# A change to a kernel

A Trainium2 kernel in raw Bass. Each change is traced through the code before it is run; then its result is given, and at the end why.

## The inputs

From the reference program:

~~~python
kernel_name = 'mk_prb_d1_jaxref_r4_4902b3'
_drawn_inputs = setup_inputs
def setup_inputs(seed: int=0):
    np.random.seed(seed)
    _w = jnp.asarray
    def _L0_attn_setup():
        import jax, jax.numpy as jnp
        import numpy as np
        DIM = 256
        H = 16
        HD = DIM // H // 2
        LAMBDA_INIT = 0.8 - 0.6 * float(np.exp(-0.3 * 0))
        EPS = 1e-05
        def _rms_norm(x, w, eps):
            return x * jax.lax.rsqrt(jnp.mean(jnp.square(x), axis=-1, keepdims=True) + eps) * w
        key = jax.random.key(seed)
        ks = jax.random.split(key, 9)
        B, N = (4, 1024)
        return {'x': jax.random.normal(ks[0], (B, N, DIM), jnp.float32), 'w_qkv': jax.random.normal(ks[1], (3 * DIM, DIM), jnp.float32) * 0.02, 'w_proj': jax.random.normal(ks[2], (DIM, DIM), jnp.float32) * 0.02, 'b_proj': jnp.zeros((DIM,), jnp.float32), 'lambda_q1': jax.random.normal(ks[3], (HD,), jnp.float32) * 0.1, 'lambda_k1': jax.random.normal(ks[4], (HD,), jnp.float32) * 0.1, 'lambda_q2': jax.random.normal(ks[5], (HD,), jnp.float32) * 0.1, 'lambda_k2': jax.random.normal(ks[6], (HD,), jnp.float32) * 0.1, 'sub_norm_w': jnp.ones((2 * HD,), jnp.float32)}
    _L0_attn_in = _L0_attn_setup()
    def _L0_ffn_setup():
        import jax, jax.numpy as jnp
        import numpy as np
        B, S, D, E, F = (4, 512, 256, 8, 1024)
        key = jax.random.key(seed)
        k0, k1, k2, k3 = jax.random.split(key, 4)
        x = jax.random.normal(k0, (B, S, D), dtype=jnp.float32)
        wg = jax.random.normal(k1, (D, E), dtype=jnp.float32) * 0.02
        w_gate = jax.random.normal(k2, (E, D, F), dtype=jnp.float32) * 0.02
        w_down = jax.random.normal(k3, (E, F, D), dtype=jnp.float32) * 0.02
        return {'x': x, 'wg': wg, 'w_gate': w_gate, 'w_down': w_down}
    _L0_ffn_in = _L0_ffn_setup()
    _d = {'L0_attn_x': _L0_attn_in['x'], 'L0_attn_w_qkv': _L0_attn_in['w_qkv'], 'L0_attn_w_proj': _L0_attn_in['w_proj'], 'L0_attn_b_proj': _L0_attn_in['b_proj'], 'L0_attn_lambda_q1': _L0_attn_in['lambda_q1'], 'L0_attn_lambda_k1': _L0_attn_in['lambda_k1'], 'L0_attn_lambda_q2': _L0_attn_in['lambda_q2'], 'L0_attn_lambda_k2': _L0_attn_in['lambda_k2'], 'L0_attn_sub_norm_w': _L0_attn_in['sub_norm_w'], 'L0_ffn_wg': _L0_ffn_in['wg'], 'L0_ffn_w_gate': _L0_ffn_in['w_gate'], 'L0_ffn_w_down': _L0_ffn_in['w_down']}
    _x0 = _d['L0_attn_x']
    _d['L0_attn_x'] = jax.random.normal(jax.random.fold_in(jax.random.key(seed), 1), (4, 1024, 256), dtype=_x0.dtype)
    del _x0
    return _d
def setup_inputs(seed=0):
    import zlib
    import numpy as np
    out = dict(_drawn_inputs(seed))
    spreads = {'L0_attn_b_proj': (0.0, 0.1), 'L0_attn_sub_norm_w': (1.0, 0.2)}
    factors = {'L0_attn_lambda_q1': 64.0,
     'L0_attn_lambda_k1': 64.0,
     'L0_attn_lambda_q2': 8.0,
     'L0_attn_lambda_k2': 8.0}
    for name, (base, spread) in spreads.items():
        noise = np.random.default_rng([zlib.crc32(name.encode()), seed]).standard_normal(out[name].shape)
        drawn = base * np.exp(spread * noise) if base else spread * noise
        out[name] = jnp.asarray(drawn.astype(out[name].dtype))
    for name, factor in factors.items():
        out[name] = (out[name] * factor).astype(out[name].dtype)
    return out
~~~

## The kernel

This version passes the check below. Parts that the changes do not touch are left out, as marked.

~~~python
from contextlib import ExitStack
import numpy as np
import concourse.bass as bass
from concourse import mybir
P = 128
F32 = mybir.dt.float32
F32R = mybir.dt.float32r
BF16 = mybir.dt.bfloat16
I32 = mybir.dt.int32
ALU = mybir.AluOpType
ACT = mybir.ActivationFunctionType
AX = mybir.AxisListType
B, N, D = 4, 1024, 256
H, HD = 16, 8
VW = 2 * HD
T = B * N
NT = T // P
TB = N // P
KC = D // P
E, F = 8, 1024
C = 2 * T // E
FC = F // P
G = B * H
NTERM = 6
STACK = NTERM * HD
NEG = 2
SLOTS = 4
PSLOTS = 8
PV_FIRST, PV_LAST = 9, 37
TURN_AT = 5
INVERT_AT = 7
# ... lines 32 to 37 stand in the diff
STEPS = 2 * KG
NO_MAXIMUM_AT = (1, 5, 6, 12, 16, 21, 25, 30)
HALVES = STEPS - len(NO_MAXIMUM_AT)
VP = VW + 1
QUAD = 32
LAMBDA_INIT = 0.8 - 0.6 * float(np.exp(-0.3 * 0))
EPS = 1e-5
SCALE = float(HD) ** -0.5
# ... lines 46 to 54 left out
NPART = 3
PARTS = 3
TILES = E * C // P
GROUP = 8
BETWEEN = 18
# ... lines 60 to 62 left out
HIGH_AT = (10, 11)
GATES_AT, GELU_AT = 12, 13
HEAD_AT = 5
FIRST_CODE = 134 * 2 ** 7
TO_INTEGER = 3.0 * 2.0 ** 22
RUNS = ((0, 3, 0), (3, 2, 1), (5, 1, 2))
HEAD_DMAS = 2 * 2 * len(RUNS)
# ... lines 70 to 75 stand in the diff
        def sb(name, shape, dt):
            return ctx.enter_context(nc.sbuf_tensor(name, shape, dt))
        def sem(name):
            return ctx.enter_context(nc.semaphore(name))
        q_stack = nc.dram_tensor("q_stack", (NPART, G, 2, HD, N), BF16, kind="Internal").ap()
        k_stack = nc.dram_tensor("k_stack", (NPART, G, 2, HD, N), BF16, kind="Internal").ap()
        full_stack = nc.dram_tensor("full_stack", (G, FULL, 2, N), BF16, kind="Internal").ap()
        v_heads = nc.dram_tensor("v_heads", (G, P, TB, VP), F32, kind="Internal").ap()
        token_rows = nc.dram_tensor("token_rows", (T, D), F32, kind="Internal").ap()
        expert_rows = nc.dram_tensor("expert_rows", (E * C, D), F32, kind="Internal").ap()
        SLAB_X, SLAB_T, SLAB_V, SLAB_R = NT * D, KC * T, 2 * W_PART + 2 * H * TB * VP, 3 * 4 * CH
        slab_at = -(-nc.sbuf_base // 32) * 32
        sb("slab", [P, SLAB_X + SLAB_T + SLAB_V + SLAB_R], F32)
        def at(name, columns, first):
            return nc.alloc_sbuf_tensor_at(name, [P, columns], F32, offset=slab_at + 4 * first)
        def rounded_at(name, columns, first):
            return nc.alloc_sbuf_tensor_at(name, [P, columns], F32R, offset=slab_at + 4 * first)
        arena_x = at("arena_x", SLAB_X, 0)
        arena_t = at("arena_t", SLAB_T, SLAB_X)
        arena_v = at("arena_v", SLAB_V, SLAB_X + SLAB_T)
        arena_r = at("arena_r", SLAB_R, SLAB_X + SLAB_T + SLAB_V)
        arena_q = sb("arena_q", [P, 5 * N], F32)
        qk_ring = sb("qk_ring", [P, MAX_SLOTS, 2, N], BF16)
        later_slots = arena_q[:, :].bitcast(BF16).rearrange("p (k i n) -> p k i n", k=5, i=2)
        v_ring = sb("v_ring", [P, SLOTS, 2, TB, VP], F32)
        slabs_r = arena_r[:, :].rearrange("p (a n) -> p a n", a=3)
        xn = arena_x[:, :].rearrange("p (t d) -> p t d", t=NT)
        acc = xn
# ... lines 104 to 107 left out
        V_STAGE = H * TB * VP
        v_stage = [slab[:, first:first + V_STAGE].rearrange("p (h t w) -> p h t w", h=H, t=TB)
                   for slab, first in ((arena_v, 2 * W_PART), (arena_v, 2 * W_PART + V_STAGE), (arena_r, 4 * CH))]
        w_ring = [arena[:, 0:4 * W_PART].rearrange("p (w i n) -> p w i n", w=2, i=2) for arena in (arena_v, arena_x)]
        w_parts = [rounded_at(f"w_parts{s}", 4 * W_PART, first)[:, :].rearrange("p (w i n) -> p w i n", w=2, i=2)
                   for s, first in ((0, SLAB_X + SLAB_T), (1, 0))]
        gate_parts = [w_parts[s][:, 0].rearrange("p i (k f) -> p i k f", k=KC) for s in range(2)]
        down_parts = [w_parts[s][:, 1].rearrange("p i (f d) -> p i f d", f=FC) for s in range(2)]
        att = arena_v[:, 0:G * TB * VW].rearrange("p (t g w) -> p t g w", t=TB, g=G)
        att_rows = arena_v[:, 0:G * TB * VW].rearrange("p (t n) -> p t n", t=TB)
        parts = arena_q[:, 0:PARTS * 3 * N // 2].bitcast(BF16).rearrange("p (s c n) -> p s c n", s=PARTS, c=3)
        rest = sb("rest", [P, 2, N], F32)
        w_qk = sb("w_qk", [P, KC, 2 * D], F32)
        max_qk = [qk_ring[:, k] for k in range(MAX_SLOTS)]
        score_qk = [later_slots[:, k] for k in range(SCORE_SLOTS)]
        w_v_router = sb("w_v_router", [P, KC, D + E], F32)
# ... lines 124 to 126 left out
        lam_in = sb("lam_in", [P, 4, HD], F32)
        lam_prod = sb("lam_prod", [P, 2, HD], F32)
# ... lines 129 to 134 left out
        before = sb("before", [P, P], BF16)
        ones_bf = sb("ones_bf", [P, N], BF16)
# ... lines 137 to 141 left out
        logits = sb("logits", [P, NT, E], F32)
        lg_work = sb("lg_work", [P, NT, E], F32)
        lg_rest = sb("lg_rest", [P, NT, E], F32)
        expert_m8 = sb("expert_m8", [P, E], F32)
# ... lines 146 to 148 left out
        mask = sb("mask", [P, 2, NT, E], F32)
        mask_bf = sb("mask_bf", [P, 2, NT, E], BF16)
        earlier = sb("earlier", [P, 2, NT + 1, E], BF16)
# ... lines 152 to 157 left out
        slot = sb("slot", [P, 2, NT], F32)
# ... lines 159 to 172 left out
        row_half = sb("row_half", [P, 2, 2, 2 * TB], F32)
        row_neg = sb("row_neg", [P, 2, 2 * TB], F32)
        neg_parts = sb("neg_parts", [P, 2, 2, NEG, TB], BF16)
        neg_blocks = sb("neg_blocks", [P, 2, QUAD], BF16)
        neg_halves = neg_parts[:].rearrange("p k s a t -> p k (s a t)").rearrange("p k (a u) -> p k a u", a=NEG)
        o_turned_sb = sb("o_turned_sb", [P, 2, TB, QUAD], F32)
        inv_sum = sb("inv_sum", [P, 2, TB], F32)
        o_scaled = sb("o_scaled", [P, 2, TB, VW], F32)
        o_head = sb("o_head", [P, TB, VW], F32)
        o_square = sb("o_square", [P, TB, VW], F32)
        gathered = sb("gathered", [P, 2, 2, D], F32)
        sq_sum = sb("sq_sum", [P, G * TB], F32)
# ... lines 185 to 253 left out
        max_in = [sem(f"max_in{i}") for i in range(MAX_SLOTS)]
        score_in = [sem(f"score_in{i}") for i in range(SCORE_SLOTS)]
        v_in = [sem(f"v_in{i}") for i in range(SLOTS)]
        ones_set = sem("ones_set")
        neg_in = [sem(f"neg_in{i}") for i in range(MAX_SLOTS)]
        full_out = [sem(f"full_out{i}") for i in range(MAX_SLOTS)]
# ... lines 260 to 266 left out
        st_psum = sem("st_psum")
        exp_done = sem("exp_done")
        pv_done = sem("pv_done")
        o_cleared = sem("o_cleared")
        o_turned = sem("o_turned")
        inv_ready = sem("inv_ready")
        lam_applied = sem("lam_applied")
        scaled_ready = sem("scaled_ready")
        o_summed = sem("o_summed")
        att_ready = sem("att_ready")
        sq_step = sem("sq_step")
        x_again = sem("x_again")
        gather_in = [sem(f"gather_in{i}") for i in range(2)]
        acc_ready = sem("acc_ready")
        sq_ready = sem("sq_ready")
        xb_ready = sem("xb_ready")
        estimated = sem("estimated")
        root_step = sem("root_step")
        normed = sem("normed")
        ot_psum = sem("ot_psum")
        ot_copied = sem("ot_copied")
        ot_ready = sem("ot_ready")
# ... lines 289 to 292 left out
        x_tiles = x.rearrange("b (t p) d -> p (b t) d", p=P)
        out_tiles = out.rearrange("b (t p) d -> p (b t) d", p=P)
        N_SMALL = 4
        ROOT_HEADS = ((0, H), (H, 2 * H), (2 * H, 3 * H), (3 * H, G - 4), (G - 4, G))
# ... lines 297 to 301 left out
        LN_CHUNK = 8
        LATE_HALVES = 2 * (2 * TB * G - EARLY)
        halves_before = [min(LATE_HALVES, HALVES * (step // STEPS) + step % STEPS - sum(k < step % STEPS for k in NO_MAXIMUM_AT))
                         for step in range(STEPS * G + 1)]
        join_steps = [next(step for step in range(STEPS * G + 1) if halves_before[step] >= 2 * 2 * TB * (h + 1 - EARLY_HEADS))
                      for h in range(G)]
        def pv_step(kg):
            return PV_FIRST + kg * (PV_LAST - PV_FIRST) // (KG - 1)
        def half_at(g, i):
            step = STEPS * g + i
# ... lines 312 to 315 left out
        def neg_turn_step(h):
            return join_step(h) + (30 if h < G - 4 else 16)
        def invert_step(g):
            return STEPS * (g + 1) + INVERT_AT
        def join_chunk(h):
            return (2 * TB * h + 2 * TB - 1) // BETWEEN + 1
        def store_step(h):
            return neg_turn_step(h) // STEPS + 1
        def score_load_step(h):
            return max(h - SCORE_SLOTS + 1, store_step(h) if h in late_heads else 0)
# ... lines 326 to 332 stand in the diff
            return 2 * ((n + 1) % 3)
        def rows_bank(n):
            return ROWS_BANK if n > 0 else FIRST_ROWS_BANK
        late_heads = range(next(h for h in range(G) if join_chunk(h) >= 2 * E), G)
        def from_first(eng, s, value):
            if not isinstance(value, int) or value > 0:
                eng.wait_ge(s, value)
        def root_columns(k):
            return slice(TB * ROOT_HEADS[k][0], TB * ROOT_HEADS[k][1])
# ... lines 342 to 345 left out
        def half_of(n):
            g, j = divmod(n, STEPS)
# ... lines 348 to 356 left out
        def _(sp):
            w_columns = w_qkv_t.rearrange("(k p) n -> p k n", p=P)
            sp.dma_start(w_v_router[:, :, D:D + E], wg.rearrange("(k p) e -> p k e", p=P)).then_inc(w_v_in, 16)
            for i in range(NT // LN_CHUNK):
                tiles = slice(LN_CHUNK * i, LN_CHUNK * (i + 1))
                if i >= 2:
                    sp.wait_ge(x_in[i - 2], 16)
                sp.dma_start(xn[:, tiles, :], x_tiles[:, tiles, :]).then_inc(x_in[i], 16)
# ... lines 365 to 373 left out
            def store_rows(b):
                sp.wait_ge(xn_ready, TB * (b + 1))
                sp.dma_start(token_rows[b * N:(b + 1) * N, :].rearrange("(t p) d -> p t d", p=P),
                             xn[:, b * TB:(b + 1) * TB, :]).then_inc(xn_out, 16)
            def store_v(b):
                sp.wait_ge(v_copied, TB * (b + 1))
                sp.dma_start(v_heads[b * H:(b + 1) * H].rearrange("h p t w -> p h (t w)"),
                             v_stage[b % 3].rearrange("p h t w -> p h (t w)")).then_inc(v_out[b % 3], 16)
            for b in range(B - 1):
                store_rows(b)
            store_v(0)
            store_rows(B - 1)
# ... lines 386 to 419 stand in the diff
                if g < EARLY_HEADS:
                    for s in range(2):
                        rows = max_qk[k][HALF * s + STACK:HALF * s + SROWS, 0, :].rearrange("r (t b i) -> r t b i", b=P // QUAD, i=QUAD)
                        for b in range(P // QUAD):
                            first = QUAD * b + NEG * TB * s
                            sp.dma_start(rows[:, :, b, :], neg_blocks[first:first + NEG * TB, g % 2, :]).then_inc(neg_in[k], 16)
                else:
                    for b in range(P // QUAD):
# ... lines 428 to 437 stand in the diff
                return rows[bass.ds(n * CH, CH), :].rearrange("(t p) d -> p t d", p=P)
            for b in range(B):
                for m in range(4):
                    n = 4 * b + m
                    stack = q_stack if m < 2 else k_stack
                    g0 = b * H + (m % 2) * (H // 2)
                    sp.wait_ge(parts_ready, n + 1)
                    sp.dma_start(stack[:, g0:g0 + H // 2].rearrange("j g s d n -> (g s d) j n"), parts[:, n % PARTS]).then_inc(parts_out[n % PARTS], 16)
                    if n == 2:
                        sp.wait_ge(v_out[0], 32)
                        for s in (1, 2):
                            sp.wait_ge(v_out[s], 16)
                        load_down(0, 0)
                    if n == HEAD_AT:
                        sp.wait_ge(ones_set, 1)
# ... lines 453 to 459 stand in the diff
            load_gate(1, 1)
            load_down(1, 1)
            def expert_step(n):
                e, s = n // 2, n % 2
                if n + 1 < MAX_SLOTS:
                    load_for_max(n + 1)
                for h in range(late_heads.start):
                    if join_chunk(h) + 1 == n:
# ... lines 468 to 476 stand in the diff
                sp.wait_ge(down_copied, 4 * n + 4)
                sp.dma_start(chunk(expert_rows, n), rows_out[:, s]).then_inc(rows_stored[s], 16)
                if s == 1 and e + 2 < E:
                    sp.wait_ge(down_psum, 4 * n + 4)
                    load_gate(e + 2, e % 2)
# ... lines 482 to 510 stand in the diff
                sp.wait_ge(y_ready, t + OUT_TILES)
                sp.dma_start(out_tiles[:, t:t + OUT_TILES, :], acc[:, t:t + OUT_TILES, :]).then_inc(stored, 16)
            sp.wait_ge(stored, 16 * NT // OUT_TILES)
        @block.gpsimd
        def _(pool):
            nc.gpsimd.memset(zeros, 0.0).then_inc(consts, 1)
            nc.gpsimd.memset(ones_bf[:], 1.0).then_inc(consts, 1)
# ... lines 518 to 524 left out
            nc.gpsimd.iota(expert_m8[:], pattern=[[1, E]], base=-E, channel_multiplier=0,
# ... lines 526 to 535 left out
            for k in range(MAX_SLOTS):
                nc.gpsimd.memset(max_qk[k], 1.0).then_inc(ones_set, 1)
# ... lines 538 to 545 left out
            pool.wait_ge(xn_out, 16 * B)
# ... lines 547 to 553 left out
            for s in range(PARTS):
                pool.wait_ge(parts_out[s], stored_by(4 * B - 1, s))
            pool.wait_ge(qk_psum, 4 * B)
            def scale_heads(g):
                pool.wait_ge(inv_ready, g + 1)
                nc.gpsimd.tensor_tensor(inv_sum[:], inv_sum[:], half_factor[:].unsqueeze(2).broadcast_to([P, 2, TB]),
                                        ALU.mult).then_inc(lam_applied, 1)
                pool.wait_ge(lam_applied, g + 1)
                nc.gpsimd.tensor_tensor(o_scaled[:], o_turned_sb[:, :, :, 0:VW],
                                        inv_sum[:].unsqueeze(3).broadcast_to([P, 2, TB, VW]), ALU.mult).then_inc(scaled_ready, 1)
# ... lines 564 to 568 left out
            def square_sums(g):
# ... lines 570 to 574 left out
                w, n = VW // 2, 1
                while w > 1:
                    pool.wait_ge(sq_step, 4 * g + n)
                    nc.gpsimd.tensor_tensor(o_square[:, :, 0:w], o_square[:, :, 0:w], o_square[:, :, w:2 * w],
                                            ALU.add).then_inc(sq_step, 1)
                    w, n = w // 2, n + 1
                pool.wait_ge(sq_step, 4 * g + n)
# ... lines 582 to 589 stand in the diff
                    for s in range(2):
                        pool.wait_ge(rows_stored[s], 16 * E)
                if t >= 2:
                    pool.wait_ge(acc_ready, 2 * (t - 1))
                nc.gpsimd.indirect_dma_start(
                    out=gathered[:, t % 2, c, :], out_offset=None, in_=expert_rows,
                    in_offset=bass.IndirectOffsetOnAxis(ap=slot_i[:, c, t:t + 1], axis=0)).then_inc(gather_in[t % 2], 16)
            def combine(u):
# ... lines 598 to 601 left out
                for c in range(2):
# ... lines 603 to 607 left out
                    nc.gpsimd.tensor_tensor(acc[:, u, :], acc[:, u, :], gathered[:, u % 2, c, :],
# ... lines 609 to 624 left out
            def normalize_heads(k):
                first, last = ROOT_HEADS[k]
                heads = att[:, :, first:last, :]
                factors = inv_rms[:, root_columns(k)].rearrange("p (h t) -> p t h", h=last - first)
                pool.wait_ge(root_step, ROOT_STEPS * (k + 1))
                nc.gpsimd.tensor_tensor(heads, heads, factors.unsqueeze(3).broadcast_to([P, TB, last - first, VW]),
# ... lines 631 to 636 left out
            def neg_split(g):
                whole, one = row_neg[:, g % 2, :], ones_bf[:, 0:2 * TB]
# ... lines 639 to 657 left out
            for n in range(2 * E):
                hidden_low(n, 0)
                hidden_low(n, 1)
                for h in range(late_heads.start):
                    if join_chunk(h) == n:
# ... lines 663 to 665 left out
                if n // 2 + 1 < E:
                    next_weights_low(n)
                if n + 2 < 2 * E:
                    find_rows(n + 2)
            for g in range(G):
                for h in late_heads:
                    if (g == 0 or invert_step(g - 1) < join_step(h)) and join_step(h) <= invert_step(g):
                        neg_split(h)
                if g + 1 in ROOT_AT:
                    refine_root(ROOT_AT.index(g + 1))
                    normalize_heads(ROOT_AT.index(g + 1))
# ... lines 677 to 690 left out
        def _(act):
            def deviation(i):
                tiles = slice(LN_CHUNK * i, LN_CHUNK * (i + 1))
                act.wait_ge(var_ready, i + 1)
                nc.scalar.activation(std[:, tiles], mean_var[:, tiles, 1], ACT.Sqrt).then_inc(std_ready, 1)
            def copy_v(n):
                act.wait_ge(v_psum, n + 1)
                b, t = n // TB, n % TB
# ... lines 699 to 701 left out
                nc.scalar.copy(logits[:, n, :], banks[:, 4 + n % 4, D:D + E]).then_inc(v_copied, 1)
# ... lines 703 to 729 left out
            def first_weights_high(which, loaded):
                act.wait_ge(loaded[0], 16)
# ... lines 732 to 734 left out
            for n in range(4 * B):
# ... lines 736 to 738 left out
                if n + 1 < 4 * B:
# ... lines 740 to 752 left out
            def next_weights_high(n):
                s, which = 1 - n // 2 % 2, n % 2
                loaded = gate_in if which == 0 else down_in
                act.wait_ge(loaded[s], 16 * (n // 4) + 16 * (1 + n // 2 % 2))
                nc.scalar.copy(w_parts[s][:, which, HI], w_ring[s][:, which, LO]).then_inc(w_high, 1)
            for n in range(2 * E):
                for f in range(FC):
# ... lines 760 to 763 left out
                    if n == 0 and f == 1:
                        middle(4 * B - 1)
                if n // 2 + 1 < E:
                    next_weights_high(n)
                if n + 1 < 2 * E:
# ... lines 769 to 771 left out
            def attention_step(g):
                for i in range(STEPS):
                    kg, qh = divmod(i, 2)
                    if qh == 0 and KG * g + kg >= PSLOTS:
                        act.wait_ge(pv_done, KG * g + kg - PSLOTS + 1)
                    act.wait_ge(st_psum, STEPS * g + i + 1)
                    nc.scalar.activation(probs[:, kg % PSLOTS, qh, :], banks[:, st_bank(STEPS * g + i), :],
                                         ACT.Exp).then_inc(exp_done, 1)
            for g in range(G):
                attention_step(g)
# ... lines 782 to 787 left out
        def _(dve):
# ... lines 789 to 793 left out
            def mean_variance(i):
                dve.wait_ge(x_in[i], 16)
                tiles = range(LN_CHUNK * i, LN_CHUNK * (i + 1))
                for t in tiles:
                    last = nc.vector.bn_stats(stats[:, t, :], xn[:, t, :])
                link(last)
                for t in tiles:
                    last = nc.vector.bn_aggr(mean_var[:, t, :], stats[:, t, :])
                link(last)
                var = mean_var[:, LN_CHUNK * i:LN_CHUNK * (i + 1), 1]
                nc.vector.tensor_scalar(var, var, EPS, None, ALU.add).then_inc(var_ready, 1)
            def normalize(i):
                tiles = slice(LN_CHUNK * i, LN_CHUNK * (i + 1))
                dve.wait_ge(std_ready, i + 1)
                link(nc.vector.reciprocal(rstd[:, tiles], std[:, tiles]))
# ... lines 809 to 823 left out
            def over_experts(ap, tiles):
                return ap.unsqueeze(2).broadcast_to([P, tiles, E])
            m8 = expert_m8[:].unsqueeze(1).broadcast_to([P, GROUP, E])
            def choose(c, lg, tiles):
                work = lg_work[:, tiles, :]
                link(nc.vector.tensor_reduce(top[:, c, tiles], lg, AX.X, ALU.max))
                link(nc.vector.tensor_tensor(work, lg, over_experts(top[:, c, tiles], GROUP), ALU.is_equal))
                link(nc.vector.tensor_tensor(work, work, m8, ALU.mult))
                link(nc.vector.tensor_reduce(choice_m8[:, c, tiles], work, AX.X, ALU.min))
                link(nc.vector.tensor_tensor(mask[:, c, tiles, :], m8, over_experts(choice_m8[:, c, tiles], GROUP), ALU.is_equal))
            for i in range(NT // GROUP):
                tiles = slice(GROUP * i, GROUP * (i + 1))
                dve.wait_ge(v_copied, GROUP * (i + 1))
                choose(0, logits[:, tiles, :], tiles)
                link(nc.vector.scalar_tensor_tensor(out=lg_rest[:, tiles, :], in0=mask[:, 0, tiles, :], scalar=-3.0e38,
                                                    in1=logits[:, tiles, :], op0=ALU.mult, op1=ALU.add))
                choose(1, lg_rest[:, tiles, :], tiles)
                link(nc.vector.tensor_copy(mask_bf[:, :, tiles, :], mask[:, :, tiles, :]))
                for t in range(GROUP * i, GROUP * (i + 1)):
                    last = nc.vector.tensor_tensor(earlier[:, :, t + 1, :], earlier[:, :, t, :], mask_bf[:, :, t, :], ALU.add)
                    if t + 1 < NT:
                        link(last)
            last.then_inc(mask_ready, 1)
# ... lines 847 to 858 left out
            def find_slots():
# ... lines 860 to 864 left out
                link(nc.vector.tensor_scalar(slot[:], choice_m8[:], float(E), float(C), ALU.add, ALU.mult))
                link(nc.vector.tensor_tensor(slot[:], slot[:], loc[:], ALU.add))
                nc.vector.tensor_copy(slot_i[:], slot[:])
                link(nc.vector.tensor_scalar(slot_tile[:], slot[:], 0.5 - P / 2, 1.0 / P, ALU.add, ALU.mult))
                link(nc.vector.tensor_scalar(slot_tile[:], slot_tile[:], TO_INTEGER, None, ALU.add))
                link(nc.vector.tensor_scalar(slot_tile[:], slot_tile[:], TO_INTEGER, None, ALU.subtract))
                nc.vector.scalar_tensor_tensor(out=low_bf[:], in0=slot_tile[:], scalar=-float(P), in1=slot[:],
# ... lines 872 to 874 left out
            def over(ap, rows):
                return ap[:].rearrange("p c t -> p (c t)").unsqueeze(1).broadcast_to([P, rows, 2 * NT])
            HALF_S, QUARTER = TILES // 2, P // 4
            def tile_is(h):
                rows = slice(h * HALF_S, (h + 1) * HALF_S)
                nc.vector.tensor_tensor(tile_side[:, rows, :], numbers[:, rows.start + 1:rows.stop + 1, :], over(tile_bf, HALF_S),
                                        ALU.is_equal).then_inc(sides_ready, 1)
            def tile_tokens(h):
                rows = slice(h * HALF_S, (h + 1) * HALF_S)
                dve.wait_ge(code_step, 6)
                dve.wait_ge(sides_ready, 6)
                nc.vector.tensor_tensor(tile_side[:, rows, :], tile_side[:, rows, :], over(token_code, HALF_S),
                                        ALU.mult).then_inc(sides_ready, 1)
            def low_is(q):
                rows = slice(q * QUARTER, (q + 1) * QUARTER)
                nc.vector.tensor_tensor(low_side[:, rows, :], numbers[:, rows, :], over(low_bf, QUARTER),
# ... lines 891 to 905 left out
            for n in range(4 * B):
# ... lines 907 to 923 left out
                if n + 1 < 4 * B:
# ... lines 925 to 943 left out
            def smax(m):
                g, j = divmod(m, 2 * TB)
# ... lines 946 to 951 left out
            def half_max(n):
                g, u, h = half_of(n)
                dve.wait_ge(half_psum, n + 1)
                if n % STEPS == 0:
# ... lines 956 to 958 left out
            def neg_join(g):
                if g < EARLY_HEADS:
                    dve.wait_ge(smax_done, 2 * TB * (g + 1))
                else:
                    dve.wait_ge(half_done, STEPS * (g + 1 - EARLY_HEADS))
# ... lines 964 to 967 left out
            def neg_turn(g):
                dve.wait_ge(neg_ready, 2 * g + 2)
                if g >= 2:
                    dve.wait_ge(neg_in[(g - 2) % MAX_SLOTS], neg_landed(g - 2))
# ... lines 972 to 977 left out
            def expert_step(n):
                e, s = n // 2, n % 2
                first = BETWEEN * n
                for h in range(late_heads.start):
                    if join_chunk(h) == n:
                        neg_join(h)
                for j in range(3):
                    smax(first + j)
                if n == 0:
                    split_low(4 * B - 1)
                for j in range(3, 6):
                    smax(first + j)
                for h in range(late_heads.start):
                    if join_chunk(h) == n:
                        neg_turn(h)
                for j in range(6, 12):
                    smax(first + j)
                if n + 1 < 2 * E:
# ... lines 996 to 999 left out
                for j in range(12, 15):
                    smax(first + j)
                down_sum(n, 1)
                down_sum(n, 2)
                for j in range(15, 18):
                    smax(first + j)
# ... lines 1006 to 1008 left out
            for n in range(2 * E):
                expert_step(n)
            dve.wait_ge(down_copied, 8 * E)
            nc.vector.memset(o_columns(), 0.0).then_inc(o_cleared, 1)
            def o_turn(g):
                dve.wait_ge(pv_done, KG * (g + 1))
                from_first(dve, scaled_ready, g)
# ... lines 1016 to 1026 left out
            def add_projected(t):
                dve.wait_ge(acc_ready, 2 * t + 2)
                dve.wait_ge(y_psum, t + 1)
                nc.vector.tensor_tensor(acc[:, t, :], banks[:, Y_BANKS[t % 3], 0:D], acc[:, t, :], ALU.add).then_inc(y_ready, 1)
            def attention_step(g):
                for i in range(STEPS):
                    for h in late_heads:
                        if join_step(h) == STEPS * g + i:
                            neg_join(h)
                    n = half_at(g, i)
                    if n is not None:
                        half_max(n)
                    if i == TURN_AT and g > 0:
                        o_turn(g - 1)
                    if i == INVERT_AT and g > 0:
                        o_invert(g - 1)
                    if g in ROOT_AT and i == 8:
                        estimate_root(ROOT_AT.index(g))
                    for h in late_heads:
                        if neg_turn_step(h) == STEPS * g + i:
                            neg_turn(h)
            for g in range(G):
                attention_step(g)
# ... lines 1050 to 1053 left out
            for t in range(NT + LEAD):
                if t == 0:
                    o_turn(G - 1)
                if t < NT:
                    tile_low(t)
                if t == 0:
                    o_invert(G - 1)
# ... lines 1061 to 1065 left out
        def _(pe):
            pe.wait_ge(consts, 4)
            def v_and_logits(quad):
                for n in range(4 * quad, 4 * quad + 4):
                    if n >= 4:
                        pe.wait_ge(v_copied, n - 3)
                    for c in range(KC):
                        mm = pe.matmul(banks[:, 4 + n % 4, 0:D + E], xn_t[:, c, n * P:(n + 1) * P], w_v_router[:, c, :],
# ... lines 1074 to 1090 left out
            def count_earlier():
# ... lines 1092 to 1095 left out
                pe.matmul(counts[:, NT * E:2 * NT * E], ones_bf[:, 0:P], earlier[:, 0, NT, :].unsqueeze(1).broadcast_to([P, NT, E]),
# ... lines 1097 to 1103 left out
            def turn_rows(n):
                s = n % 2
                pe.wait_ge(rows_in_s[s], 64 * (n // 2 + 1))
                from_first(pe, rows_t_ready, 2 * n)
# ... lines 1108 to 1111 left out
            def qk_tokens(b, c, half):
                return xn_t[:, c, b * N + half * CH:b * N + (half + 1) * CH]
            def q_tokens(b, c, half):
                return xn_t[:, c, b * N:(b + 1) * N].rearrange("p (t q i) -> p q t i", t=TB, q=P // QUAD)[:, 2 * half:2 * half + 2]
            pe.wait_ge(w_qk_in, 16)
            for n in range(4 * B):
# ... lines 1118 to 1122 left out
                for half in range(2):
                    for c in range(KC):
                        mm = pe.matmul(banks[:, qk_bank(n) + half, :], w_qk[:, c, m * P:(m + 1) * P],
                                       qk_tokens(b, c, half) if m >= 2 else q_tokens(b, c, half),
# ... lines 1127 to 1134 left out
            def expert_smax(n, j):
                m = BETWEEN * n + j
                g = m // (2 * TB)
                if m % (2 * TB) == 0:
                    pe.wait_ge(max_in[g % MAX_SLOTS], HEAD_DMAS * 16 * (g // MAX_SLOTS + 1))
                if j == 2:
                    from_first(pe, down_copied, 4 * n)
                elif j == 12:
                    pe.wait_ge(gelu_done, FC * (n + 1) + 2)
                elif j == 14:
                    if n + 1 < 2 * E:
# ... lines 1146 to 1148 left out
                else:
                    from_first(pe, smax_done, first_of_bank(m))
# ... lines 1151 to 1154 left out
            def smax_matmuls(m):
                g, j = divmod(m, 2 * TB)
                qt, h = j // 2, j % 2
                for s in range(2):
                    rows = slice(HALF * s, HALF * s + STACK)
                    mm = pe.matmul(banks[:, smax_bank(m) + s, :], max_qk[g % MAX_SLOTS][rows, 0, qt * P:(qt + 1) * P],
                                   max_qk[g % MAX_SLOTS][rows, 1, h * CH:(h + 1) * CH], start=True, stop=True)
                mm.then_inc(smax_psum, 1)
            def half_scores(n):
                g, u, h = half_of(n)
                if n % STEPS == 0:
                    pe.wait_ge(max_in[g % MAX_SLOTS], HEAD_DMAS * 16 * (g // MAX_SLOTS + 1))
                if n >= len(HALF_BANKS):
                    pe.wait_ge(half_done, n - len(HALF_BANKS) + 1)
                for c in range(2):
                    for s in range(2):
                        rows = slice(HALF * s, HALF * s + STACK)
                        column = HALF * (1 - s) + QUAD * c
                        mm = pe.matmul(banks[column:column + QUAD, half_bank(n), :],
                                       max_qk[g % MAX_SLOTS][rows, 0, KEYS * u + QUAD * c:KEYS * u + QUAD * (c + 1)],
                                       max_qk[g % MAX_SLOTS][rows, 1, h * CH:(h + 1) * CH], start=True, stop=True)
                mm.then_inc(half_psum, 1)
            def scores_t(g, kg, qh):
                i = 2 * kg + qh
                pe.wait_ge(exp_done, STEPS * g + i + 1)
                for c in range(2):
                    for s in range(2):
                        rows = slice(HALF * s, HALF * s + SROWS)
                        column = HALF * s + QUAD * c
                        mm = pe.matmul(banks[column:column + QUAD, st_bank(STEPS * g + i), :],
                                       score_qk[g % SCORE_SLOTS][rows, 1, KEYS * kg + QUAD * c:KEYS * kg + QUAD * (c + 1)],
                                       score_qk[g % SCORE_SLOTS][rows, 0, qh * CH:(qh + 1) * CH], start=True, stop=True)
                mm.then_inc(st_psum, 1)
            def pv(g, kg):
                if kg == 0:
                    from_first(pe, o_turned, g)
                    pe.wait_ge(v_in[g % SLOTS], 32 * (g // SLOTS + 1))
                pe.wait_ge(exp_done, STEPS * g + 2 * kg + 2 + len(ST_BANKS))
                for c in range(4):
                    columns = slice(c % 2 * CH // 2, (c % 2 + 1) * CH // 2)
                    for s in range(2):
                        rows = slice(KEYS * s, KEYS * (s + 1))
                        mm = pe.matmul(o_columns()[QUAD * c:QUAD * c + VP, s, :], v_ring[rows, g % SLOTS, kg % 2, kg // 2, :],
                                       probs[rows, kg % PSLOTS, c // 2, columns], start=(kg == 0), stop=(kg == KG - 1),
                                       skip_group_check=True)
                mm.then_inc(pv_done, 1)
            def down_tile(n, f, t):
# ... lines 1202 to 1207 left out
                tokens = slice(t * P, (t + 1) * P)
# ... lines 1209 to 1214 left out
            def expert_step(n):
                e = n // 2
                if n % 2 == 0:
                    if e == 0:
                        pe.wait_ge(rest_ready, 4 * B - 1)
# ... lines 1220 to 1225 left out
                for f in range(FC):
# ... lines 1227 to 1232 left out
                    if n == 0 and f == 0:
                        pe.wait_ge(rest_ready, 4 * B)
# ... lines 1235 to 1246 left out
                if n + 1 < 2 * E:
# ... lines 1248 to 1270 left out
            for n in range(2 * E):
                expert_step(n)
            pe.wait_ge(down_copied, 8 * E)
            pe.wait_ge(o_cleared, 1)
            def pv_before(g, i):
                for kg in range(KG):
                    if g > 0 and pv_step(kg) == STEPS + i:
                        pv(g - 1, kg)
                for kg in range(KG):
                    if pv_step(kg) == i:
                        pv(g, kg)
            def turn_tile(t):
                if t == 0:
                    pe.wait_ge(half_done, LATE_HALVES)
                pe.wait_ge(normed, t // TB + 1 if t < NT - TB else len(ROOT_HEADS))
                if t >= OT_SLOTS:
                    pe.wait_ge(ot_ready, t - OT_SLOTS + 1)
                for c in range(KC):
                    mm = pe.transpose(banks[:, OT_TURN_BANK + t % OT_SLOTS, c * P:(c + 1) * P],
                                      att_rows[:, t % TB, t // TB * D + c * P:t // TB * D + (c + 1) * P], ident[:])
                mm.then_inc(ot_psum, 1)
            def project_tile(t, c):
                if c == 0:
                    if t == 0:
                        pe.wait_ge(proj_split, 2)
                        pe.wait_ge(o_turned, G)
                    pe.wait_ge(ot_ready, t + 1)
                    if t >= 3:
                        pe.wait_ge(y_ready, t - 2)
                for i, (o, w) in enumerate(TERMS):
                    mm = pe.matmul(banks[:, Y_BANKS[t % 3], 0:D], o_parts[:, t % OT_SLOTS, o, c, :], proj_parts[:, w, c, :],
                                   start=(c == 0 and i == 0), stop=(c == KC - 1 and i == len(TERMS) - 1))
# ... lines 1303 to 1309 stand in the diff
                    scores_t(g, kg, qh)
                    n = half_at(g, i)
                    if n is not None:
                        half_scores(n)
            for g in range(G):
                attention_step(g)
            for kg in range(KG):
                if pv_step(kg) >= STEPS:
                    pv(G - 1, kg)
# ... lines 1319 to 1324 left out
def kernel(L0_attn_x, L0_attn_w_qkv, L0_attn_w_proj, L0_attn_b_proj, L0_attn_lambda_q1, L0_attn_lambda_k1,
# ... lines 1326 to 1330 left out
    arrays = {
# ... lines 1332 to 1334 left out
        "b_proj": np.broadcast_to(np.asarray(L0_attn_b_proj), (P, D)),
        "lambdas": np.broadcast_to(lambdas, (P, 4 * HD)),
# ... lines 1337 to 1346 left out
    args["out"] = nc.dram_tensor("y_out_dram", (B, N, D), F32, kind="ExternalOutput").ap()
# ... lines 1348 to 1350 left out
~~~

## The check

Each version is built for the chip and then run in the instruction-level simulator with its race detector on. The run must end, and the outputs must be finite and agree with the reference within bounds. A version can fail by a data race, a semaphore race, a deadlock, NaN or inf, wrong values, a read of memory that it has not written, or a refusal by the build. The simulator fills memory that was never written with NaN and refuses most reads of bytes that still belong to an earlier tile.

## Change 1, to the kernel above

~~~diff
--- before.py
+++ after.py
@@ -32,6 +32,7 @@
 MAX_SLOTS = 4
 SCORE_SLOTS = 3
 EARLY_HEADS = 18
+PHASES = 8
 EARLY = 2 * 8 * EARLY_HEADS
 KEYS = 64
 KG = N // KEYS
@@ -70,6 +71,8 @@
 HALF = 64
 SROWS = STACK + NEG
 FULL = HALF + SROWS
+PIECES = ((0, 25), (25, SROWS), (HALF, HALF + 25), (HALF + 25, FULL))
+X_PIECES = 16
 def build_program(nc, x, w_qkv_t, w_proj_t, b_proj, lambdas, norm_w, wg, w_gate, w_down, out):
     ctx = ExitStack()
     with ctx:
@@ -326,7 +329,7 @@
         def neg_landed(h):
             return 16 * sum(8 if k < EARLY_HEADS else 4 for k in range(h % MAX_SLOTS, h + 1, MAX_SLOTS))
         def full_landed(h):
-            return 16 * (h // MAX_SLOTS + 1)
+            return 16 * len(PIECES) * (h // MAX_SLOTS + 1)
         def stored_by(n, s):
             return 16 * ((n - s) // PARTS + 1)
         def qk_bank(n):
@@ -386,34 +389,39 @@
             load_gate(0, 0)
             for b in range(1, B):
                 store_v(b)
-            def load_plane(slot, loaded, g, s, plane):
-                for at, terms, part in RUNS:
-                    row = HALF * s + at * HD
-                    to = slot[row:row + terms * HD, plane, :]
-                    if plane == 0:
-                        rows = q_stack[part:part + 1, g, s].broadcast_to([terms, HD, N])
-                    else:
-                        rows = k_stack[0:terms, g, s]
-                    sp.dma_start(to, rows).then_inc(loaded, 16)
-            def load_for_max(g):
-                k = g % MAX_SLOTS
+            def load_run(g, s, plane, run):
+                at, terms, part = RUNS[run]
+                row = HALF * s + at * HD
+                to = max_qk[g % MAX_SLOTS][row:row + terms * HD, plane, :]
+                if plane == 0:
+                    rows = q_stack[part:part + 1, g, s].broadcast_to([terms, HD, N])
+                else:
+                    rows = k_stack[0:terms, g, s]
+                sp.dma_start(to, rows).then_inc(max_in[g % MAX_SLOTS], 16)
+            def load_plane(g, s, plane):
+                for run in range(len(RUNS)):
+                    load_run(g, s, plane, run)
+            def free_for_max(g):
                 if g < MAX_SLOTS:
                     sp.wait_ge(ones_set, g + 1)
                 else:
-                    sp.wait_ge(full_out[k], full_landed(g - MAX_SLOTS))
+                    sp.wait_ge(full_out[g % MAX_SLOTS], full_landed(g - MAX_SLOTS))
+            def load_for_max(g):
+                free_for_max(g)
                 for s in range(2):
                     for plane in range(2):
-                        load_plane(max_qk[k], max_in[k], g, s, plane)
-            def load_for_scores(g):
+                        load_plane(g, s, plane)
+            def load_score_piece(g, piece):
                 k = g % SCORE_SLOTS
-                sp.wait_ge(full_out[g % MAX_SLOTS], full_landed(g))
-                if g >= SCORE_SLOTS:
-                    sp.wait_ge(st_psum, STEPS * (g - SCORE_SLOTS + 1))
-                sp.dma_start(score_qk[k][0:FULL], full_stack[g]).then_inc(score_in[k], 16)
-            def load_v(g):
-                for s in range(2):
-                    sp.dma_start(v_ring[KEYS * s:KEYS * (s + 1), g % SLOTS].rearrange("k i t w -> k i (t w)"),
-                                 v_heads[g].rearrange("(i k) t w -> k i (t w)", i=2)).then_inc(v_in[g % SLOTS], 16)
+                first, last = PIECES[piece]
+                if piece == 0:
+                    sp.wait_ge(full_out[g % MAX_SLOTS], full_landed(g))
+                    if g >= SCORE_SLOTS:
+                        sp.wait_ge(st_psum, STEPS * (g - SCORE_SLOTS + 1))
+                sp.dma_start(score_qk[k][first:last], full_stack[g, first:last]).then_inc(score_in[k], 16)
+            def load_v_half(g, s):
+                sp.dma_start(v_ring[KEYS * s:KEYS * (s + 1), g % SLOTS].rearrange("k i t w -> k i (t w)"),
+                             v_heads[g].rearrange("(i k) t w -> k i (t w)", i=2)).then_inc(v_in[g % SLOTS], 16)
             def neg_rows_in(g):
                 k = g % MAX_SLOTS
                 sp.wait_ge(neg_turned, g + 1)
@@ -428,10 +436,12 @@
                         first = HALF * (1 - b // 2) + STACK
                         rows = max_qk[k][first:first + NEG, 0, :].rearrange("r (u b i) -> r u b i", b=2, i=QUAD)
                         sp.dma_start(rows[:, :, b % 2, :], neg_blocks[QUAD * b:QUAD * (b + 1), g % 2, :]).then_inc(neg_in[k], 16)
-            def store_full(g):
+            def store_piece(g, piece):
                 k = g % MAX_SLOTS
-                sp.wait_ge(neg_in[k], neg_landed(g))
-                sp.dma_start(full_stack[g], max_qk[k][0:FULL]).then_inc(full_out[k], 16)
+                first, last = PIECES[piece]
+                if piece == 0:
+                    sp.wait_ge(neg_in[k], neg_landed(g))
+                sp.dma_start(full_stack[g, first:last], max_qk[k][first:last]).then_inc(full_out[k], 16)
             def load_down(e, s):
                 sp.dma_start(w_ring[s][:, 1, LO].rearrange("p (f d) -> p f d", f=FC), w_down[bass.ds(e, 1)].rearrange("e (k p) d -> p (e k) d", p=P)).then_inc(down_in[s], 16)
             def chunk(rows, n):
@@ -453,7 +463,7 @@
                         for s in (0, 2):
                             sp.wait_ge(parts_out[s], stored_by(s, s))
                     if HEAD_AT <= n < HEAD_AT + 4:
-                        load_plane(max_qk[0], max_in[0], 0, (n - HEAD_AT) // 2, (n - HEAD_AT) % 2)
+                        load_plane(0, (n - HEAD_AT) // 2, (n - HEAD_AT) % 2)
             for s in range(PARTS):
                 sp.wait_ge(parts_out[s], stored_by(4 * B - 1, s))
             sp.wait_ge(map_psum, 1)
@@ -468,9 +478,11 @@
                         load_for_max(h + MAX_SLOTS)
                 for h in range(SCORE_SLOTS):
                     if join_chunk(h) + 2 == n:
-                        load_for_scores(h)
+                        for piece in range(len(PIECES)):
+                            load_score_piece(h, piece)
                 if n < SLOTS:
-                    load_v(n)
+                    for half in range(2):
+                        load_v_half(n, half)
                 for h in range(late_heads.start):
                     if join_chunk(h) == n:
                         neg_rows_in(h)
@@ -482,29 +494,57 @@
                     load_down(e + 2, e % 2)
                 for h in range(late_heads.start):
                     if join_chunk(h) == n:
-                        store_full(h)
+                        for piece in range(len(PIECES)):
+                            store_piece(h, piece)
             for n in range(2 * E):
                 expert_step(n)
-            sp.dma_start(acc, x_tiles).then_inc(x_again, 16)
-            def attention_step(g):
+            X_TILES = NT // X_PIECES
+            def load_x(j):
+                tiles = slice(X_TILES * j, X_TILES * (j + 1))
+                sp.dma_start(acc[:, tiles, :], x_tiles[:, tiles, :]).then_inc(x_again, 16)
+            def max_runs(g, h, phase, phases):
+                runs = [(s, plane, run) for s in range(2) for plane in range(2) for run in range(len(RUNS))]
+                share = len(runs) // len(phases)
+                at = phases.index(phase)
+                if at == 0:
+                    free_for_max(h)
+                for s, plane, run in runs[share * at:share * (at + 1)]:
+                    load_run(h, s, plane, run)
+            def attention_phase(g, phase):
+                from_first(sp, st_psum, STEPS * g + STEPS // PHASES * phase)
                 for h in late_heads:
+                    if neg_turn_step(h) // STEPS + 1 == g and phase == 0:
+                        neg_rows_in(h)
                     if store_step(h) == g:
-                        store_full(h)
-                for h in range(late_heads.start):
-                    if g == 0 and join_chunk(h) + 1 >= 2 * E:
-                        load_for_max(h + MAX_SLOTS)
+                        if h < G - 4 and 1 <= phase <= 4:
+                            store_piece(h, phase - 1)
+                        if h >= G - 4 and phase == 1:
+                            for piece in range(len(PIECES)):
+                                store_piece(h, piece)
                 for h in range(SCORE_SLOTS, G):
                     if score_load_step(h) == g:
-                        load_for_scores(h)
+                        if h < G - 4 and phase >= 4:
+                            load_score_piece(h, phase - 4)
+                        if h >= G - 4 and phase in (4, 5):
+                            for piece in range(2 * (phase - 4), 2 * (phase - 3)):
+                                load_score_piece(h, piece)
                 if 1 <= g <= G - SLOTS:
-                    sp.wait_ge(pv_done, KG * g)
-                    load_v(g - 1 + SLOTS)
+                    if phase == 2:
+                        sp.wait_ge(pv_done, KG * g)
+                        load_v_half(g - 1 + SLOTS, 0)
+                    if phase == 3:
+                        load_v_half(g - 1 + SLOTS, 1)
+                for h in range(late_heads.start):
+                    if g == 0 and join_chunk(h) + 1 >= 2 * E and phase < 4:
+                        max_runs(g, h + MAX_SLOTS, phase, (0, 1, 2, 3))
                 for h in late_heads:
-                    if store_step(h) == g and h + MAX_SLOTS < G:
-                        load_for_max(h + MAX_SLOTS)
-                for h in late_heads:
-                    if neg_turn_step(h) // STEPS == g:
-                        neg_rows_in(h)
+                    if store_step(h) == g and h + MAX_SLOTS < G and phase >= 5:
+                        max_runs(g, h + MAX_SLOTS, phase, (5, 6, 7))
+                if phase == 0 and g < X_PIECES:
+                    load_x(g)
+            def attention_step(g):
+                for phase in range(PHASES):
+                    attention_phase(g, phase)
             for g in range(G):
                 attention_step(g)
             for t in range(0, NT, OUT_TILES):
@@ -582,8 +622,8 @@
                 nc.gpsimd.tensor_tensor(sq_sum[:, TB * g:TB * (g + 1)], o_square[:, :, 0], o_square[:, :, 1],
                                         ALU.add).then_inc(sq_ready, 1)
             def add_bias(t):
-                if t == 0:
-                    pool.wait_ge(x_again, 16)
+                if t % (NT // X_PIECES) == 0:
+                    pool.wait_ge(x_again, 16 * (t // (NT // X_PIECES) + 1))
                 nc.gpsimd.tensor_tensor(acc[:, t, :], acc[:, t, :], b_sb[:], ALU.add).then_inc(xb_ready, 1)
             def gather(t, c):
                 if t == 0 and c == 0:
@@ -1303,7 +1343,7 @@
                 if c == KC - 1:
                     mm.then_inc(y_psum, 1)
             def attention_step(g):
-                pe.wait_ge(score_in[g % SCORE_SLOTS], 16 * (g // SCORE_SLOTS + 1))
+                pe.wait_ge(score_in[g % SCORE_SLOTS], 16 * len(PIECES) * (g // SCORE_SLOTS + 1))
                 for i in range(STEPS):
                     kg, qh = divmod(i, 2)
                     pv_before(g, i)
~~~

### Trace

1. Hunks in order.
- New `PHASES`, `PIECES`, `X_PIECES`.
- `full_landed` is scaled by 4.
- The max loads become `load_run`/`load_plane`/`free_for_max`. Score loads and `v_ring` loads are split by piece (`score_in`, `v_in`).
- `store_full` becomes `store_piece` (`full_out`).
- The head-0 call and the expert-step calls are adapted.
- The single `acc` load becomes 16 loads on `x_again`. SP's attention step becomes 8 phases, each but the first of head 0 behind a `st_psum` wait, and `neg_rows_in` moves.
- `add_bias` waits on partial counts of `x_again`.
- PE's `score_in` wait is scaled by 4.

2. Do the pieces cover what is read? SROWS = 48+2 = 50 and FULL = 114. The pieces are 0:25, 25:50, 64:89 and 89:114. `scores_t` reads rows `HALF * s` to `HALF * s + SROWS`, which is 0:50 and 64:114. Rows 50:64 are no longer copied, and the printed matmuls do not touch them. Closed.

3. Are the counts right? `full_out[k]` gets 4*16 = 64 per head, and `full_landed(0)` = 64, `full_landed(4)` = 128. `score_in[k]` gets 64 per head. PE waits 64 at g=0, 128 at g=3 and 64*22 at g=63. A later head's four pieces enter a slot only after `st_psum` reaches `STEPS * (g - SCORE_SLOTS + 1)`. PE reaches that after its wait on the previous load, so no foreign increment can meet the wait. Likewise `full_out` of head h+4 begins after head h's full count was consumed.

4. Are all 12 runs of a head loaded? There are 2*2*3 = 12 runs. Phases (5,6,7) have share 4, giving 0:4, 4:8 and 8:12. Phases (0..3) have share 3, giving 0:3 up to 9:12. HEAD_DMAS = 12 matches. `free_for_max` runs at the first share only, and SP is in order, so later runs are issued after it. Closed.

5. Can the later max loads starve PE? STEPS = 32 and HALVES = 24. A late head has 32 halves, so it joins about every 42.7 steps. Head h+4 starts its halves near join(h)+128. Its load waits for at most `st_psum` 32*store_step+28, at most about join+30+32+28 = join+90. For g=0, `join_chunk(15)` = 255//18+1 = 15, so head 19 loads in phases 0..3, waiting for at most 12. Its halves start near step 43. `join_step` itself is left out; its printed table gives these numbers. No cycle here.

6. Does the moved `neg_rows_in` come before its store? It runs in phase 0 of g = neg_turn_step//32+1, which equals `store_step(h)`. Store piece 0 runs in phase 1 and waits for `neg_in`. `neg_turn(h+2)` comes about 85 steps after `neg_turn(h)` (71 across the 30/16 boundary), while the rows go out within 32, so `neg_blocks` is freed in time. For h=63 the table reaches 1472 = 24*61+8 halves at step 61*32+11 = 1963. Adding 16 gives 1979, so the store is at g=62. That is below G, and the call happens.

7. Do score loads come after stores? With `score_load_step == store_step`, stores go in phases 1..4 and loads in 4..7. Within phase 4 the store is issued first, and load piece 0 then waits for the full `full_out`. For h=63, all stores go in phase 1 of g=62 and loads in 4 and 5, waiting for at most 32*62+20. PE needs them at head 63. No deadlock.

8. Is the V slot free? `pv(g-1)` ends at step 37, which is step 5 of head g. Phase 2 waits for `st_psum` 32g+8 and then `pv_done` 16g. Both halves follow that wait in SP's order, and PE waits for 32 per round. Closed.

9. Is `acc` free before the x loads? Its bytes held the second weight ring. Each `load_x` follows `expert_step(15)`, whose SP wait is `down_copied` 64, the same place as the old load. The slices are 2 tiles each, and 16 of them cover NT = 32.

10. Which increments can meet the new `x_again` waits? SP issues `sp.dma_start(acc[:, tiles, :], x_tiles[:, tiles, :]).then_inc(x_again, 16)` for j=0..15, one at phase 0 of each head 0..15. The only printed reader is `pool.wait_ge(x_again, 16 * (t // (NT // X_PIECES) + 1))`: t=0 needs 16, t=2 needs 32, t=16 needs 144, t=30 needs 256. Before the change one DMA fed one wait for 16.

11. Does anything order load j+1 after the completion of load j? SP never waits on `x_again`. Between the two it waits on `st_psum`, `neg_turned`, `neg_in`, `full_out` and `pv_done`, none of which carries load j's completion directly. At g=1, `load_x(1)` needs `st_psum` 32, a PE count from head 0. PE reaches that with no dependence on x. Both loads can therefore be in flight. The Trainium skill's DMA page says completion is not FIFO per issuing engine, and that two in-flight DMAs sharing one semaphore can satisfy a lower wait with the later one's increments. Value 16 can then be made of a mix of both loads' increments, while tiles 0:2 have not all landed.

12. Could the placement of `add_bias` hide this? Its calls are in left-out lines. Placed late, all 16 loads may be issued by its wait for 16. Placed early, Pool work could feed back to PE through `scaled_ready`, `o_turned` and `pv`. That path is long: `pv(g,0)` needs `o_turn(g-1)`, which needs only `scale_heads(g-2)`. Load g+1 is thus not held behind a Pool wait for load g in any ordinary placement. The last wait, 256, is unambiguous. Where a wait is ambiguous, the tensor_tensor reading `acc[:, t, :]` also lacks an order with its own load.

13. The other split transfers all wait for complete groups, and deadlock looks absent. Loads a whole head apart would usually land in order, so values would likely be right; the weakness is in the ordering. The forecast is a semaphore race on `x_again`, with the unordered read of `acc` as the second form of the same fault. Doubt remains over how strictly one queue's DMAs are treated and over the hidden calls of `add_bias`.

Verdict before the run: it fails with a semaphore race (chance of passing: 30 in 100).

### Result

The version failed with a semaphore race.

~~~text
SemaphoreRace: SP (I-720) increments semaphore 199:x_again from 16 to 32 and is not ordered after Pool (I-3501)'s wait for it >= 16, which can be met by SP (I-684) (incremented it to 16) and also by this update: on hardware the wait may pass after either.
~~~

## Trying a fix

Step 11 found this fault: I-720 is `load_x(1)`, raising `x_again` from 16 to 32 while Pool's wait for 16 (I-3501) should count only I-684, `load_x(0)`. Each load must follow its predecessor's increments; an SP wait supplies that for every partial count without new semaphores.

~~~diff
--- before.py
+++ after.py
@@ -501,4 +501,5 @@
             X_TILES = NT // X_PIECES
             def load_x(j):
+                from_first(sp, x_again, 16 * j)
                 tiles = slice(X_TILES * j, X_TILES * (j + 1))
                 sp.dma_start(acc[:, tiles, :], x_tiles[:, tiles, :]).then_inc(x_again, 16)
~~~

SP now waits for 16 * j before issuing load j, so the increments beyond any Pool threshold come after the increments it counted, and every earlier slice has landed. The final total stays 256. The new wait depends only on a load already issued without Pool's help, so it closes no cycle. A second fault hidden by the first, in the moved `neg_rows_in` or the split stores, remains the main risk; the other waits count whole groups. Chance of passing: 87 in 100.

The patched version passed the check.

The run confirms the semaphore race cured; the patched version was not run on a chip. The program and the whole split stay, but two x loads no longer overlap. "Each load must follow" overstates: separate semaphores, awaited in `add_bias`, would also serve. "Without Pool's help" is false: from `load_x(3)` on, the loads stand behind counts of `st_psum` that PE reaches only after `pv(2, 0)`, which Pool feeds through `scaled_ready`. Still no cycle, since load j-1 is already issued.

## Why change 1 failed

The deciding rule is in the Trainium skill's DMA page: a DMA semaphore adds up separate engine completions, so two in-flight DMAs that share one can pass a partial wait before the earlier has landed. An increment beyond the count is safe when it is ordered after the wait or after the increments that the wait counted. Before the change one DMA fed one wait for its full 16. A chip can be harmed too: `add_bias` could read tiles that have not landed. How often is not run.

The trace in hindsight. The forecast was right. Steps 10 and 11 decided it, and both hold. One figure in step 6 is false for one pair: by the printed table `neg_turn` of head 18 is at step 43 + 30 = 73 and that of head 16 no earlier than step 30, so they are at most 43 steps apart, not about 85. Head 16's rows likely still go out in phase 0 of head 1, at `st_psum` 32, so the step's conclusion stands; this rests on `join_step`, whose body is left out. Step 5 rested on it too and took its numbers from the printed table. Its distance of about 128 steps is false for head 16: by that table head 20's halves start at step 86, and head 16 joins no earlier than step 0, so they are at most 86 steps apart. With head 16's store likely in head 1, head 20's load waits for at most `st_psum` 60, so that step's conclusion stands too. Step 12 reasoned about the unprinted calls of `add_bias`. Step 13's guess that loads a head apart usually land in order is not run. The result settles the doubt over one queue: the checker reports the pair although SP issues both DMAs. The unordered read of `acc[:, t, :]` is the same fault's other face, and the patched version does not have it, since load j is issued only after every earlier load has landed, so a count that Pool waits for means that its slices are in.

To carry over. When one DMA is split into several on the same semaphore, check every wait below the full total: unless each later DMA is issued after that wait, or after the increments that the wait counts, its own increments can meet it. So order the DMAs by a wait between them, wait for the whole group, or give each separately awaited group its own semaphore.
